# Two graph-convolution layers followed by an LSTM over the node sequence

A Trainium2 kernel in raw Bass, and a series of changes to it. Each change is traced through the code, then its result is given.

The kernel turns the edge lists into an adjacency count matrix, `adj`, by one-hot matmuls in PSUM, normalises `x`, and runs two graph layers as gathers of `rows` over `adj` followed by dense matmuls. The result is added to `xr`, and the LSTM's gate inputs are computed and saved to `zx_kept`. The recurrence over the nodes is solved by twelve sweeps, in which the tensor engine, from the second on, computes the hidden-state product, the scalar engine applies the gates and the vector engine scans the cell state; a flag sends unconverged inputs to a step-by-step loop. Nearly all working data are views of one SBUF tensor, `arena`, whose ranges are reused by later stages. Explicit semaphores order the engines, with one `filled` and one `emptied` semaphore per PSUM bank.

## The inputs

The reference program's inputs, by name, type and shape:

~~~text
x: float32 [1250, 512]
src: int32 [20000]
dst: int32 [20000]
L0_gnn_fc_w: float32 [512, 512]
L0_gnn_fc_b: float32 [512]
L0_gnn_w1_1: float32 [512, 512]
L0_gnn_w2_1: float32 [512, 512]
L0_gnn_b_1: float32 [512]
L0_gnn_w1_2: float32 [512, 512]
L0_gnn_w2_2: float32 [512, 512]
L0_gnn_b_2: float32 [512]
L0_ffn_W_f: float32 [1024, 512]
L0_ffn_b_f: float32 [512]
L0_ffn_W_i: float32 [1024, 512]
L0_ffn_b_i: float32 [512]
L0_ffn_W_c: float32 [1024, 512]
L0_ffn_b_c: float32 [512]
L0_ffn_W_o: float32 [1024, 512]
L0_ffn_b_o: float32 [512]
~~~

## The kernel

This version passes the check below. Parts that the changes do not touch are left out, as marked.

~~~python
from contextlib import ExitStack
import math
import concourse.bass as bass
from concourse import mybir
F32 = mybir.dt.float32
BF16 = mybir.dt.bfloat16
I32 = mybir.dt.int32
I16 = mybir.dt.int16
ALU = mybir.AluOpType
ACT = mybir.ActivationFunctionType
AX = mybir.AxisListType
P = 128
BANKS = 8
BANK = 512
ALPHA = 0.1
LAMBDA = 1.0
EPS = 1e-5
def gnn_lstm_kernel(nc, x, src, dst, fc_w, fc_b, w1_1, w2_1, b_1, w1_2, w2_2, b_2,
                    W_f, b_f, W_i, b_i, W_c, b_c, W_o, b_o, out):
    N, D = x.shape
    E = src.shape[0]
    K = D // P
    R = 125
    T = N // R
    EP = E // (2 * R)
    G = 4 * K
    NBLK = [(a, min(BANK, N - a)) for a in range(0, N, BANK)]
    B = len(NBLK)
    PER = BANK // R
    CB = -(-T // PER)
    DEG_AT = (T - PER * (CB - 1)) * R
    HOT = T * R + P - R + 3
    assert T * R == N and EP * 2 * R == E and T % 2 == 0 and EP <= P and 2 * CB < BANKS
    with ExitStack() as ctx:
        def sb(name, shape, dt=F32):
            return ctx.enter_context(nc.sbuf_tensor(name, shape, dt))
        def sem(name):
            return ctx.enter_context(nc.semaphore(name))
        X_AT = 0
        ROWS_AT = X_AT + T * D
        GW_AT = ROWS_AT + T * D
        GNN_W_AT = GW_AT + 2 * K * D
        A_AT = GNN_W_AT + 4 * K * D
        COL_AT = A_AT + T * N
        NORM_AT = COL_AT + 3 * K * N
        SPLIT_AT = ROWS_AT + G * N
        WX_AT = SPLIT_AT + 3 * D
        XT_AT = WX_AT + G * D
        W_AT = XT_AT + K * N
        HALF = K * G * P // 2
        W_END = W_AT + 3 * HALF
        END = max(W_END, NORM_AT + N)
        arena_at = -(-nc.sbuf_base // 32) * 32
        arena = sb("arena", [P, END])
        def region(at, n, parts=P):
            return arena[0:parts, at:at + n]
        xr = region(X_AT, T * D, R).rearrange("p (t d) -> p t d", t=T)
        rows = region(ROWS_AT, T * D, R).rearrange("p (t d) -> p t d", t=T)
        fcw, fct = [region(GW_AT + n * K * D, K * D).rearrange("p (k d) -> p k d", k=K) for n in range(2)]
        w11, w21, w12, w22 = [region(GNN_W_AT + n * K * D, K * D).rearrange("p (k d) -> p k d", k=K)
                              for n in range(4)]
        adj = region(A_AT, T * N, R).rearrange("p (t n) -> p t n", t=T)
        colA, h0T, aggT = [region(COL_AT + n * K * N, K * N).rearrange("p (k n) -> p k n", k=K)
                           for n in range(3)]
        at = [COL_AT]
        def early(n, parts):
            at[0] += n
            assert at[0] <= NORM_AT
            return region(at[0] - n, n, parts)
        edge_i = [early(2 * R, EP).bitcast(I32) for s in range(2)]
        edge_f = [early(2 * R, EP) for s in range(2)]
        edge_c = early(4 * EP, R).rearrange("p (s h e) -> p s h e", s=2, h=2)
        iota = early(HOT // 2, R).bitcast(I16)
        hot_src = [early(HOT // 2, R).bitcast(BF16) for h in range(4)]
        hot_dst = [early((R + 1) // 2, R).bitcast(BF16)[:, 0:R] for h in range(4)]
        zeros = early(BANK // 2, R).bitcast(BF16)
        ones = early(P // 2, R).bitcast(BF16)
        block_at = early(T, EP)
        pair_up = early(1, EP)
        pair_down = early(1, EP)
        reach = early(2, EP)
        meets = early(2 * T, EP).rearrange("p (s t) -> p s t", s=2)
        keys = early(2 * T, EP).rearrange("p (s t) -> p s t", s=2)
        ends = early(2 * T, EP).rearrange("p (s t) -> p s t", s=2)
# ... lines 85 to 93 left out
        SLOTS = 3
        split = [region(SPLIT_AT + n * D, D) for n in range(SLOTS)]
        WIN = 418
        WINS = [(a, min(WIN, N - a) if a == 0 else 416) for a in (0, 418, 834)]
        assert sum(w for _, w in WINS) == N
        Q = len(WINS)
        U = Q * K
        OPN = K * (N + 2) // 2
        LIVE = 3
# ... lines 103 to 113 left out
        norm_b = region(NORM_AT, N)
        zx_kept = nc.dram_tensor("zx_kept", [P, G * N], F32).ap()
        ident = sb("ident", [P, P])
        ones_f = sb("ones_f", [1, T])
        sums = sb("sums", [P, 2, T])
        minus_mean = sb("minus_mean", [P, T])
        norm_c = sb("norm_c", [P, T])
        bias_r = sb("bias_r", [3 * K + G, P])
        bias = sb("bias", [P, 3 * K + G])
        stats = sb("stats", [P, T, 6])
        mv = sb("mv", [P, T, 2])
        rstd = sb("rstd", [P, T])
        cell = sb("cell", [P, K])
# ... lines 127 to 136 left out
        ps = ctx.enter_context(nc.psum_tensor("ps", [P, BANKS, BANK], F32))
# ... lines 138 to 152 left out
        hot_ready = sem("hot_ready")
        sums_ready = sem("sums_ready")
        means_ready = sem("means_ready")
        squares_ready = sem("squares_ready")
        scale_ready = sem("scale_ready")
        degrees_ready = sem("degrees_ready")
        hot_used = sem("hot_used")
        counted = sem("counted")
        block_out = sem("block_out")
        filled = [sem(f"filled{b}") for b in range(BANKS)]
        emptied = [sem(f"emptied{b}") for b in range(BANKS)]
        chained = sem("chained")
        stat_ready = sem("stat_ready")
        var_ready = sem("var_ready")
        std_ready = sem("std_ready")
        root_ready = sem("root_ready")
        norm_ready = sem("norm_ready")
        cell_step = sem("cell_step")
        hT_ready = sem("hT_ready")
        folded = sem("folded")
        h_ready = sem("h_ready")
        gates_ready = sem("gates_ready")
        z_ready = sem("z_ready")
# ... lines 176 to 205 left out
        for name, c in counts.items():
            first[name] = at
            at += c
        def bank(stage, i):
            return ps[:, (first[stage] + i) % BANKS, :]
        def wait_filled(eng, stage, i):
            n = first[stage] + i
            eng.wait_ge(filled[n % BANKS], n // BANKS + 1)
        def wait_emptied(eng, stage, i):
            n = first[stage] + i
            eng.wait_ge(emptied[n % BANKS], n // BANKS + 1)
        def wait_bank(eng, stage, i):
            n = first[stage] + i
            if n >= BANKS:
                eng.wait_ge(emptied[n % BANKS], n // BANKS)
        def fill(ins, stage, i):
            ins.then_inc(filled[(first[stage] + i) % BANKS], 1)
        def empty(ins, stage, i):
            ins.then_inc(emptied[(first[stage] + i) % BANKS], 1)
        REST_LIMIT = 2.0 ** -5
        CHANGE_LIMIT = 2.0 ** -15
        class Sweep:
            def __init__(self, source, parts, keep, taken, to):
                self.source = source
                self.parts = parts
                self.keep = keep
                self.taken = taken
                self.to = to
        A, D_, E_ = 0, 2, 3
        def all_sweeps(eng, sweep, before=None):
            before = before or {}
            sweep(0, Sweep(None, (), False, (), 0))
            with eng.Fori(0, 2) as r:
                sweep(r * 2 + 1, Sweep(0, (0,), False, (), 1))
                sweep(r * 2 + 2, Sweep(1, (0,), False, (), 0))
            before.get(5, lambda: None)()
            sweep(5, Sweep(A, (0, 1, 2), True, (A,), 1))
            sweep(6, Sweep(1, (0,), False, (A,), 2))
            sweep(7, Sweep(2, (0,), False, (A,), 1))
            sweep(8, Sweep(1, (0,), False, (A,), D_))
            sweep(9, Sweep(D_, (0, 1), True, (A, D_), 1))
            before.get(10, lambda: None)()
            sweep(10, Sweep(1, (0,), False, (A, D_), E_))
            sweep(11, Sweep(E_, (0,), False, (A, D_, E_), None))
        block = ctx.enter_context(nc.Block())
        @block.sync
        def _(sp):
            for s, e in ((0, src), (1, dst)):
                sp.dma_start(edge_i[s], e.rearrange("(p t) -> p t", p=EP)).then_inc(edges_in, 16)
            sp.dma_start(xr, x.rearrange("(t p) d -> p t d", p=R)).then_inc(x_in, 16)
            at = 0
            for b in (fc_b, b_1, b_2, b_f, b_i, b_o, b_c):
                sp.dma_start(bias_r[at:at + K, :], b.rearrange("(k p) -> k p", p=P)).then_inc(bias_in, 16)
                at += K
            for to, w in ((fcw, fc_w), (w11, w1_1), (w21, w2_1), (w12, w1_2), (w22, w2_2)):
                sp.dma_start(to, w.rearrange("(k p) d -> p k d", p=P)).then_inc(w_in, 16)
            for i in range(K * B - BANKS, K * B):
                wait_emptied(sp, "agg2", i)
            for g, w in enumerate((W_f, W_i, W_o, W_c)):
                sp.dma_start(wx[:, :, g, :], w[0:D, :].rearrange("(k p) d -> p k d", p=P)).then_inc(wx_in, 16)
            for i in range(K * B - BANKS, K * B):
                wait_emptied(sp, "res2", i)
            for n in range(K * 4):
                k, g = n // 4, n % 4
                if n >= SLOTS:
                    sp.wait_ge(low_ready, n - SLOTS + 1)
                sp.dma_start(split[n % SLOTS], (W_f, W_i, W_o, W_c)[g][D + k * P:D + (k + 1) * P, :])\
                    .then_inc(piece_in[n % SLOTS], 16)
            for i in range(G * B - BANKS, G * B):
                wait_emptied(sp, "z", i)
            sp.dma_start(zx_kept, region(ROWS_AT, G * N)).then_inc(zx_saved, 16)
            sp.wait_ge(zx_saved, 16)
            sp.wait_ge(flag_ready, 1)
            with sp.If(sp.value_load(flag[0:1, 0:1], min_val=0, max_val=1) != 0):
                sp.dma_start(region(ROWS_AT, G * N), zx_kept).then_inc(zx_back, 16)
                for g, w in enumerate((W_f, W_i, W_o, W_c)):
                    sp.dma_start(wh[:, :, g, :], w[D:2 * D, :].rearrange("(k p) d -> p k d", p=P)).then_inc(wh_in, 16)
            out_v = out.rearrange("(t p) d -> p t d", p=R)
            for t in range(T):
                wait_emptied(sp, "out", t)
                sp.dma_start(out_v[:, t, :], xr[:, t, :]).then_inc(stored, 16)
            sp.wait_ge(stored, 16 * T)
        @block.gpsimd
        def _(pool):
            nc.gpsimd.memset(ident[:, :], 0.0).then_inc(consts, 1)
            nc.gpsimd.iota(iota, [[1, HOT]], base=0, channel_multiplier=0).then_inc(consts, 1)
            for to, pattern, base, step in ((block_at, [[R, T]], 0, 0), (pair_up, [[0, 1]], 1, 1),
                                            (pair_down, [[0, 1]], EP, -1)):
                nc.gpsimd.iota(to, pattern, base=base, channel_multiplier=step,
                               allow_small_or_imprecise_dtypes=True).then_inc(consts, 1)
            nc.gpsimd.memset(ones_f[:, :], 1.0).then_inc(consts, 1)
            nc.gpsimd.memset(ones, 1.0).then_inc(consts, 1)
            pool.wait_ge(consts, 7)
            nc.gpsimd.affine_select(out=ident[:, :], in_=ident[:, :], compare_op=ALU.not_equal, fill=1.0,
                                    base=0, pattern=[[-1, P]], channel_multiplier=1).then_inc(consts, 1)
            pool.wait_ge(keys_ready, 2)
            nc.gpsimd.partition_all_reduce(ends[:, :, :], keys[:, :, :], EP, bass.bass_isa.ReduceOp.max)\
                .then_inc(ends_ready, 1)
            pool.wait_ge(sums_ready, T)
            nc.gpsimd.tensor_scalar(minus_mean[0:R, :], sums[0:R, 0, :], -1.0 / D, 0.0, ALU.mult, ALU.add)\
                .then_inc(means_ready, 1)
            pool.wait_ge(squares_ready, T)
            nc.gpsimd.tensor_scalar(rstd[0:R, :], sums[0:R, 1, :], 1.0 / D, EPS, ALU.mult, ALU.add)\
                .then_inc(var_ready, 1)
            def sweep(s, sw):
                for i in range(U + 1):
                    if i < U:
                        g = gate[i % LIVE][:, :, 0:WINS[i // K][1]]
                        pool.wait_ge(unit_gated, s * (2 * U) + (2 * i + 2))
                        nc.gpsimd.tensor_tensor(g[:, 1, :], g[:, 1, :], g[:, 3, :], ALU.mult).then_inc(ig_ready, 1)
                    if i >= 1:
                        a, w = WINS[(i - 1) // K]
                        j = (i - 1) % K
                        g = gate[(i - 1) % LIVE][:, :, 0:w]
                        pool.wait_ge(tanh_ready, s * U + i)
                        if sw.to is None:
                            nc.gpsimd.tensor_tensor(hT[:, j, a:a + w], g[:, 2, :], g[:, 3, :], ALU.mult)\
                                .then_inc(state_out, 1)
                            pool.wait_ge(state_out, i)
                            nc.gpsimd.tensor_tensor(g[:, 2, :], hT[:, j, a:a + w], oper[A][:, j, 1 + a:1 + a + w],
                                                    ALU.subtract).then_inc(hidden_ready, 1)
                            continue
                        if sw.taken:
                            h, done = g[:, 2, :], hidden_ready
                        else:
                            h, done = oper[sw.to][:, j, 1 + a:1 + a + w], oper_ready
                        nc.gpsimd.tensor_tensor(h, g[:, 2, :], g[:, 3, :], ALU.mult).then_inc(done, 1)
            pool.wait_ge(started, 3)
            all_sweeps(pool, sweep)
        @block.tensor
        def _(pe):
            pe.wait_ge(consts, 8)
            pe.wait_ge(edges_f, 2)
            for s in range(2):
                for h in range(2):
                    mm = nc.tensor.transpose(ps[0:R, BANKS - 1, (2 * s + h) * EP:(2 * s + h + 1) * EP],
                                             edge_f[s][:, h * R:(h + 1) * R], ident[0:EP, 0:EP])
            mm.then_inc(edges_turned, 1)
            pe.wait_ge(zeros_ready, 1)
            pe.wait_ge(spans_ready, 1)
            with pe.Fori(0, T // 2) as np_:
                for half in range(2):
                    n = np_ * 2 + half
                    count = pe.value_load(spans[0:1, 1, bass.ds(n, 1)], min_val=1, max_val=EP // 2)
                    base = pe.value_load(spans[0:1, 2, bass.ds(n, 1)], min_val=0, max_val=T * EP)
                    pe.wait_ge(block_out, n + 1)
                    for b in range(CB):
                        nc.tensor.matmul(ps[:, CB * half + b, 0:DEG_AT + R if b == CB - 1 else PER * R],
                                         zeros[:, 0:P], zeros[:, 0:DEG_AT + R if b == CB - 1 else PER * R],
                                         start=True, stop=False, skip_group_check=True)
                    nc.tensor.nop()
                    with pe.Fori(0, count) as i:
                        for k in range(4):
# ... lines 359 to 361 left out
                            for m in range(T):
                                mm = nc.tensor.matmul(ps[:, CB * half + m // PER, m % PER * R:(m % PER + 1) * R],
                                                      hot_src[k][:, m * R:m * R + P], hot_dst[k],
                                                      start=False, stop=False, skip_group_check=True)
                            mm.then_inc(hot_used, 1)
                    nc.tensor.matmul(ps[:, CB * half, 0:1], zeros[:, 0:P], zeros[:, 0:1],
                                     start=False, stop=True, skip_group_check=True).then_inc(counted, 1)
            pe.wait_ge(block_out, T + 2)
            pe.wait_ge(bias_in, 16 * 7)
# ... lines 371 to 378 left out
            def to_columns(stage):
                for t in range(T):
                    wait_bank(pe, stage, t)
                    for k in range(K):
                        mm = nc.tensor.transpose(bank(stage, t)[:, k * R:(k + 1) * R],
                                                 rows[:, t, k * P:(k + 1) * P], ident[0:R, 0:R])
                    fill(mm, stage, t)
            def to_rows(stage, cols, ready):
                for i in ready:
                    wait_emptied(pe, *i)
                for t in range(T):
                    wait_bank(pe, stage, t)
                    for k in range(K):
                        mm = nc.tensor.transpose(bank(stage, t)[0:R, k * P:(k + 1) * P],
                                                 cols[:, k, t * R:(t + 1) * R], ident[:, :])
                    fill(mm, stage, t)
            def dense(stage, pairs):
                for f in range(K):
                    for n, (a, w) in enumerate(NBLK):
                        wait_bank(pe, stage, f * B + n)
                        for j, (wt, cols) in enumerate(pairs):
                            for k in range(K):
                                mm = nc.tensor.matmul(bank(stage, f * B + n)[:, 0:w], wt[:, k, f * P:(f + 1) * P],
                                                      cols[:, k, a:a + w], start=(j + k == 0),
                                                      stop=(j == len(pairs) - 1 and k == K - 1))
                        fill(mm, stage, f * B + n)
            def gather(stage, before):
                for i in range(T):
                    wait_emptied(pe, before, i)
                for f in range(K):
                    for n, (a, w) in enumerate(NBLK):
                        wait_bank(pe, stage, f * B + n)
                        for s in range(T):
                            mm = nc.tensor.matmul(bank(stage, f * B + n)[:, 0:w], rows[:, s, f * P:(f + 1) * P],
                                                  adj[:, s, a:a + w], start=(s == 0), stop=(s == T - 1))
                        fill(mm, stage, f * B + n)
            pe.wait_ge(ln_rows, T)
            to_columns("xT")
            wait_bank(pe, "norm", 0)
            pe.wait_ge(norm_ready, 1)
            for t in range(T):
                mm = nc.tensor.transpose(bank("norm", 0)[0:R, t:t + 1], norm_b[0:1, t * R:(t + 1) * R],
                                         ident[0:1, 0:1])
            fill(mm, "norm", 0)
            for t in range(T):
                wait_emptied(pe, "xT", t)
            dense("h0", [(fct, colA)])
            to_rows("h0r", h0T, [("h0", i) for i in range(K * B)])
            gather("agg1", "h0r")
            pe.wait_ge(folded, 4 * (1 + K))
            for i in range(K * B):
                wait_emptied(pe, "agg1", i)
            dense("res1", [(w11, aggT), (w21, h0T)])
            to_rows("res1r", colA, [("res1", i) for i in range(K * B)])
            gather("agg2", "res1r")
# ... lines 434 to 442 left out
            for g in range(G):
                for n, (a, w) in enumerate(NBLK):
# ... lines 445 to 449 left out
                    fill(mm, "z", g * B + n)
            def sweep(s, sw):
                for i in range(U if sw.parts else 0):
                    a, w = WINS[i // K]
                    j = i % K
                    if j == 0:
                        pe.wait_ge(oper_ready, s * U + (i + K - U))
                    pe.wait_ge(z_added, s * U + (i + 1 - U))
                    for q in range(4):
                        for n, part in enumerate(sw.parts):
                            for k in range(K):
                                mm = nc.tensor.matmul(ps[:, 4 * (j % 2) + q, 0:w],
                                                      w_part[part][:, k, q, j * P:(j + 1) * P],
                                                      oper[sw.source][:, k, a:a + w], start=(n + k == 0),
                                                      stop=(n == len(sw.parts) - 1 and k == K - 1))
                    mm.then_inc(unit_summed, 1)
            pe.wait_ge(low_ready, 4 * K)
            pe.wait_ge(started, 3)
            for i in range(G * B - BANKS, G * B):
                wait_emptied(pe, "z", i)
            all_sweeps(pe, sweep, {10: lambda: pe.wait_ge(started, 4)})
            pe.wait_ge(worst_ready, 1)
            nc.tensor.transpose(ps[0:1, 0, 0:P], worst[:, 0:1], ident[:, :]).then_inc(worst_turned, 1)
            pe.wait_ge(flag_ready, 1)
            with pe.If(pe.value_load(flag[0:1, 0:1], min_val=0, max_val=1) != 0):
                pe.wait_ge(wh_in, 16 * 4)
                with pe.Fori(0, N) as t:
                    pe.wait_ge(h_ready, t + 2)
                    for g in range(G):
                        for k in range(K):
                            mm = nc.tensor.matmul(ps[:, 0, g:g + 1], wh[:, k, g // K, (g % K) * P:(g % K + 1) * P],
                                                  h_now[:, k:k + 1], start=(k == 0), stop=(k == K - 1))
                    mm.then_inc(gates_ready, 1)
                pe.wait_ge(hT_ready, N)
            to_rows("out", hT, [])
        @block.scalar
        def _(act):
            def roots(n):
                act.wait_ge(var_ready, n)
                nc.scalar.activation(rstd[0:R, :], rstd[0:R, :], ACT.Sqrt).then_inc(std_ready, 1)
            def columns_out(stage, to, func, b):
                for f in range(K):
                    for n, (a, w) in enumerate(NBLK):
                        wait_filled(act, stage, f * B + n)
                        empty(nc.scalar.activation(to[:, f, a:a + w], bank(stage, f * B + n)[:, 0:w], func,
                                                   bias=bias[:, b + f:b + f + 1]), stage, f * B + n)
            act.wait_ge(x_in, 16)
            for t in range(T):
                nc.scalar.activation(rows[:, t, :], xr[:, t, :], ACT.Identity, accum_out=sums[0:R, 0, t:t + 1])\
                    .then_inc(sums_ready, 1)
            act.wait_ge(means_ready, 1)
            act.wait_ge(sums_ready, T)
            for t in range(T):
                nc.scalar.activation(rows[:, t, :], xr[:, t, :], ACT.Square, bias=minus_mean[0:R, t:t + 1],
                                     accum_out=sums[0:R, 1, t:t + 1]).then_inc(squares_ready, 1)
            roots(1)
            with act.Fori(0, T // 2) as np_:
                for half in range(2):
                    n = np_ * 2 + half
                    act.wait_ge(counted, n + 1)
# ... lines 510 to 516 left out
            for t in range(T):
                nc.scalar.activation(rows[:, t, :], xr[:, t, :], ACT.Identity, bias=minus_mean[0:R, t:t + 1],
                                     scale=rstd[0:R, t:t + 1]).then_inc(ln_rows, 1)
            act.wait_ge(degrees_ready, 1)
            nc.scalar.activation(norm_b, norm_b, ACT.Sqrt).then_inc(root_ready, 1)
            wait_emptied(act, "bias", 0)
            columns_out("h0", h0T, ACT.Identity, 0)
            columns_out("res1", colA, ACT.Relu, K)
# ... lines 525 to 544 left out
            def squared(l):
                g = gate[l % LIVE][:, :, 0:WINS[l // K][1]]
                act.wait_ge(rest_taken, l + 1)
                nc.scalar.activation(g[:, 3, :], g[:, 2, :], ACT.Square, accum_out=change[:, 0, l:l + 1])
                nc.scalar.activation(g[:, 1, :], g[:, 0, :], ACT.Square, accum_out=change[:, 1, l:l + 1])\
                    .then_inc(oper_ready, 1)
            def sweep(s, sw):
                for i in range(U + 1):
                    if i < U:
                        a, w = WINS[i // K]
                        g = gate[i % LIVE][:, :, 0:w]
                        if sw.parts:
                            act.wait_ge(z_added, s * U + (i + 3 - U))
                        elif i >= LIVE:
                            act.wait_ge(oper_ready, i - LIVE + 1)
                        if sw.keep:
                            act.wait_ge(oper_ready, s * U + (i - LIVE + 1))
                        z = g if sw.parts and not sw.keep else z4[:, :, i % K, a:a + w]
                        nc.scalar.activation(g[:, 0:3, :], z[:, 0:3, :], ACT.Sigmoid).then_inc(unit_gated, 1)
                        nc.scalar.activation(g[:, 3, :], z[:, 3, :], ACT.Tanh).then_inc(unit_gated, 1)
                    if i >= 1:
                        w = WINS[(i - 1) // K][1]
                        act.wait_ge(cells_ready, s * U + i)
                        nc.scalar.activation(gate[(i - 1) % LIVE][:, 3, 0:w], cells[:, (i - 1) % K, 0:w],
                                             ACT.Tanh).then_inc(tanh_ready, 1)
                    if i >= 2 and sw.to is None:
                        squared(i - 2)
                if sw.to is None:
                    squared(U - 1)
# ... lines 574 to 586 left out
        def _(dve):
            link_n = [0]
            def link(ins):
                link_n[0] += 1
                ins.then_inc(chained, 1)
                dve.wait_ge(chained, link_n[0])
            def normalize(n):
                for t in range(T):
                    nc.vector.bn_stats(stats[0:R, t, :], xr[:, t, :]).then_inc(stat_ready, 1)
                dve.wait_ge(stat_ready, T)
                for t in range(T):
                    ins = nc.vector.bn_aggr(mv[0:R, t, :], stats[0:R, t, :])
                link(ins)
                nc.vector.tensor_scalar(rstd[0:R, :], mv[0:R, :, 1], EPS, None, ALU.add).then_inc(var_ready, 1)
                dve.wait_ge(std_ready, n)
                link(nc.vector.reciprocal(rstd[0:R, :], rstd[0:R, :]))
                for t in range(T):
                    nc.vector.tensor_scalar(rows[:, t, :], xr[:, t, :], mv[0:R, t, 0:1], rstd[0:R, t:t + 1],
                                            ALU.subtract, ALU.mult).then_inc(ln_rows, 1)
            def rows_out(stage):
                for t in range(T):
                    wait_filled(dve, stage, t)
                    empty(nc.vector.tensor_scalar(rows[:, t, :], bank(stage, t)[0:R, :], norm_c[0:R, t:t + 1],
                                                  None, ALU.mult), stage, t)
            def sums_out(stage):
                for f in range(K):
                    for n, (a, w) in enumerate(NBLK):
                        wait_filled(dve, stage, f * B + n)
                        empty(nc.vector.scalar_tensor_tensor(
                            out=aggT[:, f, a:a + w], in0=bank(stage, f * B + n)[:, 0:w], scalar=1.0 - ALPHA,
                            in1=norm_b[:, a:a + w], op0=ALU.mult, op1=ALU.mult), stage, f * B + n)
# ... lines 618 to 627 left out
            link(nc.vector.tensor_reduce(reach[:, 1:2], edge_f[1], AX.X, ALU.max))
            dve.wait_ge(consts, 7)
            nc.vector.tensor_scalar(meets[:, 0, :], block_at, reach[:, 1:2], None, ALU.is_le)
            link(nc.vector.tensor_scalar(meets[:, 1, :], block_at, float(R - 1), reach[:, 0:1], ALU.add, ALU.is_ge))
            link(nc.vector.tensor_tensor(meets[:, 0, :], meets[:, 0, :], meets[:, 1, :], ALU.mult))
            nc.vector.tensor_scalar(keys[:, 0, :], meets[:, 0, :], pair_up, None, ALU.mult).then_inc(keys_ready, 1)
            nc.vector.tensor_scalar(keys[:, 1, :], meets[:, 0, :], pair_down, None, ALU.mult).then_inc(keys_ready, 1)
            dve.wait_ge(edges_turned, 1)
            nc.vector.tensor_copy(edge_c.rearrange("p s h e -> p (s h e)"),
                                  ps[0:R, BANKS - 1, 0:4 * EP]).then_inc(edges_ready, 1)
            dve.wait_ge(ends_ready, 1)
            link(nc.vector.tensor_scalar(ends[0:1, 0, :], ends[0:1, 0, :], 1.0, None, ALU.max))
# ... lines 640 to 650 left out
            link(nc.vector.tensor_tensor(span[:, 2, :], meets[0:1, 0, :], span[:, 1, :], ALU.subtract))
            nc.vector.tensor_copy(spans[:, :, :], span[:, :, :]).then_inc(spans_ready, 1)
            dve.wait_ge(edges_ready, 1)
            dve.wait_ge(spans_ready, 1)
# ... lines 655 to 667 left out
            dve.wait_ge(std_ready, 1)
            nc.vector.reciprocal(rstd[0:R, :], rstd[0:R, :]).then_inc(scale_ready, 1)
            dve.wait_ge(scale_ready, 1)
            nc.vector.tensor_tensor(minus_mean[0:R, :], minus_mean[0:R, :], rstd[0:R, :], ALU.mult)\
                .then_inc(scale_ready, 1)
            dve.wait_ge(block_out, T + 2)
            nc.vector.tensor_scalar(norm_b, norm_b, 1.0, None, ALU.max).then_inc(degrees_ready, 1)
            wait_filled(dve, "bias", 0)
            empty(nc.vector.tensor_copy(bias[:, :], bank("bias", 0)[:, 0:3 * K + G]), "bias", 0)
            for o in range(K):
                wait_filled(dve, "fct", o)
                empty(nc.vector.tensor_copy(fct[:, :, o * P:(o + 1) * P],
                                            bank("fct", o).rearrange("p (k d) -> p k d", k=K)), "fct", o)
            dve.wait_ge(root_ready, 1)
            nc.vector.reciprocal(norm_b, norm_b).then_inc(norm_ready, 1)
            for t in range(T):
                wait_filled(dve, "xT", t)
# ... lines 685 to 692 left out
            for layer, pair in ((1, (w11, w21)), (2, (w12, w22))):
                beta = math.log(LAMBDA / layer + 1.0)
                for w, c in zip(pair, (1.0, ALPHA)):
                    nc.vector.tensor_scalar(w, w, c * beta, None, ALU.mult).then_inc(folded, 1)
                    n += 1
                    dve.wait_ge(folded, n)
                    for k in range(K):
                        d = w[:, k, k * P:(k + 1) * P]
                        nc.vector.scalar_tensor_tensor(out=d, in0=ident[:, :], scalar=c * (1.0 - beta), in1=d,
                                                       op0=ALU.mult, op1=ALU.add).then_inc(folded, 1)
                        n += 1
            dve.wait_ge(norm_ready, 1)
            rows_out("h0r")
            sums_out("agg1")
            rows_out("res1r")
            sums_out("agg2")
            for t in range(T):
                wait_filled(dve, "res2r", t)
                empty(nc.vector.tensor_tensor(xr[:, t, :], xr[:, t, :], bank("res2r", t)[0:R, :], ALU.add),
                      "res2r", t)
            for t in range(T):
# ... lines 714 to 716 left out
            for g in range(1, G, 2):
                for n, (a, w) in enumerate(NBLK):
# ... lines 719 to 722 left out
                    if m < 4 * K:
                        dve.wait_ge(high_ready, m + 1)
                        nc.vector.tensor_tensor(split[m % SLOTS], split[m % SLOTS],
                                                w_part[0][:, m // 4, m % 4, :], ALU.subtract).then_inc(rest_ready, 1)
                    if 1 <= m <= 4 * K:
                        l = m - 1
                        dve.wait_ge(mid_ready, m)
                        nc.vector.tensor_tensor(w_part[2][:, l // 4, l % 4, :], split[l % SLOTS],
                                                w_part[1][:, l // 4, l % 4, :], ALU.subtract).then_inc(low_ready, 1)
                    m += 1
            for i in range(G * B - BANKS, G * B):
                wait_emptied(dve, "z", i)
            dve.wait_ge(low_ready, 4 * K)
            for o in range(3):
                nc.vector.memset(oper[o][:, :, 0:1], 0.0).then_inc(started, 1)
            for n in range(2):
                nc.vector.memset(change[:, n, :], 0.0).then_inc(z_added, 1)
            diffs = [0]
            def sweep(s, sw):
                for i in range(U + 2):
                    if i < U and sw.parts:
                        a, w = WINS[i // K]
                        half = 4 * (i % K % 2)
                        z = z4[:, :, i % K, a:a + w]
                        dve.wait_ge(oper_ready, s * U + (i - LIVE + 1))
                        dve.wait_ge(unit_summed, s * U + (i + 1 - U))
                        nc.vector.tensor_tensor(z if sw.keep else gate[i % LIVE][:, :, 0:w], z,
                                                ps[:, half:half + 4, 0:w], ALU.add).then_inc(z_added, 1)
                    if 1 <= i <= U:
                        l = i - 1
                        w, j = WINS[l // K][1], l % K
                        g = gate[l % LIVE][:, :, 0:w]
                        last = WINS[l // K - 1][1]
                        dve.wait_ge(ig_ready, s * U + (l + 1))
                        if l >= K:
                            dve.wait_ge(tanh_ready, s * U + (l - K + 1))
                            dve.wait_ge(cells_ready, s * U + (l - K + 1))
                        nc.vector.tensor_tensor_scan(cells[:, j, 0:w], g[:, 0, :], g[:, 1, :],
                                                     0.0 if l < K else cells[:, j, last - 1:last],
                                                     ALU.mult, ALU.add).then_inc(cells_ready, 1)
                    if i >= 2 and sw.taken:
                        l = i - 2
                        a, w = WINS[l // K]
                        j = l % K
                        g = gate[l % LIVE][:, 2, 0:w]
                        dve.wait_ge(hidden_ready, (s - 5) * U + (l + 1))
                        if sw.to is None:
                            r = gate[l % LIVE][:, 0, 0:w]
                            nc.vector.tensor_tensor(r, g, oper[D_][:, j, 1 + a:1 + a + w], ALU.subtract)\
                                .then_inc(diff_step, 1)
                            diffs[0] += 1
                            dve.wait_ge(diff_step, diffs[0])
                            nc.vector.tensor_tensor(r, r, oper[E_][:, j, 1 + a:1 + a + w], ALU.subtract)\
                                .then_inc(rest_taken, 1)
                            continue
                        for n, o in enumerate(sw.taken):
                            final = n == len(sw.taken) - 1
                            if n:
                                dve.wait_ge(diff_step, diffs[0])
                            ins = nc.vector.tensor_tensor(oper[sw.to][:, j, 1 + a:1 + a + w] if final else g, g,
                                                          oper[o][:, j, 1 + a:1 + a + w], ALU.subtract)
                            ins.then_inc(oper_ready if final else diff_step, 1)
                            diffs[0] += int(not final)
            def zero_e():
                nc.vector.memset(oper[E_][:, :, 0:1], 0.0).then_inc(started, 1)
            all_sweeps(dve, sweep, {5: lambda: dve.wait_ge(zx_saved, 16), 10: zero_e})
            dve.wait_ge(oper_ready, 12 * U)
            for n in range(2):
                nc.vector.tensor_reduce(worst[:, n:n + 1], change[:, n, :], AX.X, ALU.max).then_inc(diff_step, 1)
            diffs[0] += 2
            dve.wait_ge(diff_step, diffs[0])
            nc.vector.tensor_scalar(worst[:, :], worst[:, :], 1.0 / CHANGE_LIMIT ** 2, None, ALU.mult).then_inc(diff_step, 1)
            diffs[0] += 1
            dve.wait_ge(diff_step, diffs[0])
            nc.vector.scalar_tensor_tensor(out=worst[:, 0:1], in0=worst[:, 0:1], scalar=(CHANGE_LIMIT / REST_LIMIT) ** 2,
                                           in1=worst[:, 1:2], op0=ALU.mult, op1=ALU.max).then_inc(worst_ready, 1)
            dve.wait_ge(worst_turned, 1)
            nc.vector.tensor_reduce(far[:, :], ps[0:1, 0, 0:P], AX.X, ALU.max).then_inc(diff_step, 1)
# ... lines 801 to 826 left out
_INS = ["x", "src", "dst", "L0_gnn_fc_w", "L0_gnn_fc_b", "L0_gnn_w1_1", "L0_gnn_w2_1", "L0_gnn_b_1",
        "L0_gnn_w1_2", "L0_gnn_w2_2", "L0_gnn_b_2", "L0_ffn_W_f", "L0_ffn_b_f", "L0_ffn_W_i", "L0_ffn_b_i",
        "L0_ffn_W_c", "L0_ffn_b_c", "L0_ffn_W_o", "L0_ffn_b_o"]
def kernel(**inputs):
# ... lines 831 to 836 left out
    for name in _INS:
        a = np.ascontiguousarray(inputs[name])
        arrays[f"in_{name}"] = a
        args.append(nc.dram_tensor(f"in_{name}", a.shape, mb.dt.from_np(a.dtype), kind="ExternalInput").ap())
    out = nc.dram_tensor("out_0", inputs["x"].shape, mb.dt.float32, kind="ExternalOutput").ap()
# ... lines 842 to 844 left out
~~~

## The check

Each version is built for the chip and then run in the instruction-level simulator with its race detector on. The run must end, and the outputs must be finite and agree with the reference within bounds. A version can fail by a data race (a PSUM bank conflict among them), a semaphore race, a deadlock, NaN or inf, wrong values, a read of memory that it has not written, or a refusal by the build. The simulator fills memory that was never written with NaN and refuses most reads of bytes that still belong to an earlier tile.

## Change 1, to the kernel above

~~~diff
--- before.py
+++ after.py
@@ -3,6 +3,7 @@
 import concourse.bass as bass
 from concourse import mybir
 F32 = mybir.dt.float32
+F32R = mybir.dt.float32r
 BF16 = mybir.dt.bfloat16
 I32 = mybir.dt.int32
 I16 = mybir.dt.int16
@@ -39,7 +40,7 @@
         X_AT = 0
         ROWS_AT = X_AT + T * D
         GW_AT = ROWS_AT + T * D
-        GNN_W_AT = GW_AT + 2 * K * D
+        GNN_W_AT = GW_AT + T * D
         A_AT = GNN_W_AT + 4 * K * D
         COL_AT = A_AT + T * N
         NORM_AT = COL_AT + 3 * K * N
@@ -56,12 +57,18 @@
             return arena[0:parts, at:at + n]
         xr = region(X_AT, T * D, R).rearrange("p (t d) -> p t d", t=T)
         rows = region(ROWS_AT, T * D, R).rearrange("p (t d) -> p t d", t=T)
+        rows_lo = region(GW_AT, T * D, R).rearrange("p (t d) -> p t d", t=T)
         fcw, fct = [region(GW_AT + n * K * D, K * D).rearrange("p (k d) -> p k d", k=K) for n in range(2)]
         w11, w21, w12, w22 = [region(GNN_W_AT + n * K * D, K * D).rearrange("p (k d) -> p k d", k=K)
                               for n in range(4)]
         adj = region(A_AT, T * N, R).rearrange("p (t n) -> p t n", t=T)
         colA, h0T, aggT = [region(COL_AT + n * K * N, K * N).rearrange("p (k n) -> p k n", k=K)
                            for n in range(3)]
+        def rounded(name, at, n):
+            t = nc.alloc_sbuf_tensor_at(name, [R, T * n], F32R, offset=arena_at + 4 * at)
+            return t[:, :].rearrange("p (t d) -> p t d", t=T)
+        rows_r, rows_lo_r, adj_r = [rounded(*a) for a in (("rows_r", ROWS_AT, D), ("rows_lo_r", GW_AT, D),
+                                                          ("adj_r", A_AT, N))]
         at = [COL_AT]
         def early(n, parts):
             at[0] += n
@@ -117,6 +124,8 @@
         ones_f = sb("ones_f", [1, T])
         sums = sb("sums", [P, 2, T])
         minus_mean = sb("minus_mean", [P, T])
+        many = sb("many", [P, 1])
+        many_flag = sb("many_flag", [1, 1], I32)
         norm_c = sb("norm_c", [P, T])
         bias_r = sb("bias_r", [3 * K + G, P])
         bias = sb("bias", [P, 3 * K + G])
@@ -156,6 +165,7 @@
         squares_ready = sem("squares_ready")
         scale_ready = sem("scale_ready")
         degrees_ready = sem("degrees_ready")
+        many_ready = sem("many_ready")
         hot_used = sem("hot_used")
         counted = sem("counted")
         block_out = sem("block_out")
@@ -166,6 +176,7 @@
         var_ready = sem("var_ready")
         std_ready = sem("std_ready")
         root_ready = sem("root_ready")
+        rests_ready = sem("rests_ready")
         norm_ready = sem("norm_ready")
         cell_step = sem("cell_step")
         hT_ready = sem("hT_ready")
@@ -405,12 +416,20 @@
             def gather(stage, before):
                 for i in range(T):
                     wait_emptied(pe, before, i)
+                pe.wait_ge(rests_ready, T * (1 if stage == "agg1" else 2))
+                with pe.If(pe.value_load(many_flag[0:1, 0:1], min_val=0, max_val=1) != 0):
+                    gather_parts(stage, ((rows, adj), (rows_lo, adj)))
+                with pe.Else():
+                    gather_parts(stage, ((rows_r, adj_r), (rows_lo_r, adj_r)))
+            def gather_parts(stage, parts):
                 for f in range(K):
                     for n, (a, w) in enumerate(NBLK):
                         wait_bank(pe, stage, f * B + n)
-                        for s in range(T):
-                            mm = nc.tensor.matmul(bank(stage, f * B + n)[:, 0:w], rows[:, s, f * P:(f + 1) * P],
-                                                  adj[:, s, a:a + w], start=(s == 0), stop=(s == T - 1))
+                        for j, (r, counts_) in enumerate(parts):
+                            for s in range(T):
+                                mm = nc.tensor.matmul(bank(stage, f * B + n)[:, 0:w], r[:, s, f * P:(f + 1) * P],
+                                                      counts_[:, s, a:a + w], start=(j + s == 0),
+                                                      stop=(j == 1 and s == T - 1))
                         fill(mm, stage, f * B + n)
             pe.wait_ge(ln_rows, T)
             to_columns("xT")
@@ -424,6 +443,7 @@
                 wait_emptied(pe, "xT", t)
             dense("h0", [(fct, colA)])
             to_rows("h0r", h0T, [("h0", i) for i in range(K * B)])
+            pe.wait_ge(many_ready, 1)
             gather("agg1", "h0r")
             pe.wait_ge(folded, 4 * (1 + K))
             for i in range(K * B):
@@ -603,11 +623,15 @@
                 for t in range(T):
                     nc.vector.tensor_scalar(rows[:, t, :], xr[:, t, :], mv[0:R, t, 0:1], rstd[0:R, t:t + 1],
                                             ALU.subtract, ALU.mult).then_inc(ln_rows, 1)
-            def rows_out(stage):
+            def rows_out(stage, n):
                 for t in range(T):
                     wait_filled(dve, stage, t)
-                    empty(nc.vector.tensor_scalar(rows[:, t, :], bank(stage, t)[0:R, :], norm_c[0:R, t:t + 1],
-                                                  None, ALU.mult), stage, t)
+                    nc.vector.tensor_scalar(rows_r[:, t, :], bank(stage, t)[0:R, :], norm_c[0:R, t:t + 1],
+                                            None, ALU.mult).then_inc(rests_ready, 1)
+                    dve.wait_ge(rests_ready, n * T + t + 1)
+                    empty(nc.vector.scalar_tensor_tensor(out=rows_lo_r[:, t, :], in0=bank(stage, t)[0:R, :],
+                                                         scalar=norm_c[0:R, t:t + 1], in1=rows_r[:, t, :],
+                                                         op0=ALU.mult, op1=ALU.subtract), stage, t)
             def sums_out(stage):
                 for f in range(K):
                     for n, (a, w) in enumerate(NBLK):
@@ -671,6 +695,8 @@
             nc.vector.tensor_tensor(minus_mean[0:R, :], minus_mean[0:R, :], rstd[0:R, :], ALU.mult)\
                 .then_inc(scale_ready, 1)
             dve.wait_ge(block_out, T + 2)
+            link(nc.vector.tensor_reduce(many[:, :], norm_b, AX.X, ALU.max))
+            nc.vector.tensor_scalar(many_flag[:, :], many[0:1, :], 4096.0, None, ALU.is_gt).then_inc(many_ready, 1)
             nc.vector.tensor_scalar(norm_b, norm_b, 1.0, None, ALU.max).then_inc(degrees_ready, 1)
             wait_filled(dve, "bias", 0)
             empty(nc.vector.tensor_copy(bias[:, :], bank("bias", 0)[:, 0:3 * K + G]), "bias", 0)
@@ -702,9 +728,9 @@
                                                        op0=ALU.mult, op1=ALU.add).then_inc(folded, 1)
                         n += 1
             dve.wait_ge(norm_ready, 1)
-            rows_out("h0r")
+            rows_out("h0r", 0)
             sums_out("agg1")
-            rows_out("res1r")
+            rows_out("res1r", 1)
             sums_out("agg2")
             for t in range(T):
                 wait_filled(dve, "res2r", t)
~~~

The change splits each gathered row into a float32r part, `rows_r`, and a remainder, `rows_lo_r`, and has `gather` choose by `many_flag` between float32 and float32r matmuls over both. Two things are to be checked: whether all writers of the bytes read through `rows_r`, `rows_lo_r` and `adj_r` meet the build's rule for float32r operands, and whether `rows_lo_r` is written only after the last read of `fct`.

On the vector engine `rows_out` writes through `rows_r` and `rows_lo_r`, two `F32R` tensors that `alloc_sbuf_tensor_at` lays over bytes of `arena`. `adj_r` is a third, at `A_AT`. Its name is new and no line of the diff has it as an output; the counts there are stored under `adj`, a view of `arena`. Two of the three operands have a float32r writer, and `adj_r` has none.

The last reader of `fct` is `dense("h0", [(fct, colA)])`. The "h0r" transposes follow it on the tensor engine, whose matmuls complete in program order by the Trainium skill's PSUM page, so `wait_filled(dve, stage, t)` covers those reads. This place holds.

In `gather("agg1", "h0r")` ten increments of `rests_ready` meet the wait. The Else arm's first matmul takes `rows_r`, then `adj_r`, whose bytes still belong to `arena`; the read is refused. The If arm, reached only above 4096 edges on a node, hides a second fault: `rows` over bytes written as `rows_r`. On the chip an operand is a start address with steps and names no owner; the rule that refuses this read is the simulator's.

Verdict: it reads memory that it has not written, or goes out of bounds.

Result: the version read memory that it had not written, or went out of bounds.

~~~text
RuntimeError: Attempt to read data for sbuf tensor adj_r_51 (id: 9) accessed memory that's potentially conflicting with
  - arena (line 37, 
~~~

## Change 2, to the kernel above

~~~diff
--- before.py
+++ after.py
@@ -39,7 +39,7 @@
         X_AT = 0
         ROWS_AT = X_AT + T * D
         GW_AT = ROWS_AT + T * D
-        GNN_W_AT = GW_AT + 2 * K * D
+        GNN_W_AT = GW_AT + T * D
         A_AT = GNN_W_AT + 4 * K * D
         COL_AT = A_AT + T * N
         NORM_AT = COL_AT + 3 * K * N
~~~

The change reserves `T * D` instead of `2 * K * D` columns at `GW_AT`, which moves the GNN weights, `adj`, the column buffers and `norm_b` within `arena`. Two things are to be checked: whether the moved regions share no live bytes with the later regions laid out from `ROWS_AT`, and whether `arena`, with its new `END`, fits in SBUF beside the other tensors.

With N = 1250, T = 10, D = 512 and K = 4 the reservation grows from 4096 to 5120 columns. The GNN weights now start at 15360, `adj` at 23552, `colA` at 36052 and `norm_b` at 51052. The later regions stay: z at 5120–25120, `split` and `wx` up to 34848, xT up to 39848, the weight parts up to 52136. Each still covers the same buffers as before; xT, for one, already lay over `adj`'s last 180 columns and over `colA`. The sweep buffers, placed by lines left out, are written after the "z" stage, when no printed line reads a moved buffer. The `wx` loads wait until the "agg2" banks are emptied, `split` until "res2" is. Matmuls complete in program order (the Trainium skill, PSUM page), so a filled "z" bank proves `rows` and `adj` read. The first weight piece, 256 columns at 39848, met `colA`'s tail in the passing kernel already; now five successive pieces do, behind the same order. No shared byte is live.

`END` is max(52136, 51052 + 1250) = 52302 columns, or 209208 bytes, 664 more than before. Of about 208 KiB usable, about 3,600 bytes remain. The printed `sb` shapes take 1712, and the rest are not printed, but their uses show small shapes, such as 24 columns for `change` and 2 for `worst`. The tensors fit.

Verdict: it passes the check.

Result: the version passed the check.

## Change 3, on top of change 2

~~~diff
--- before.py
+++ after.py
@@ -3,6 +3,7 @@
 import concourse.bass as bass
 from concourse import mybir
 F32 = mybir.dt.float32
+F32R = mybir.dt.float32r
 BF16 = mybir.dt.bfloat16
 I32 = mybir.dt.int32
 I16 = mybir.dt.int16
@@ -56,12 +57,18 @@
             return arena[0:parts, at:at + n]
         xr = region(X_AT, T * D, R).rearrange("p (t d) -> p t d", t=T)
         rows = region(ROWS_AT, T * D, R).rearrange("p (t d) -> p t d", t=T)
+        rows_lo = region(GW_AT, T * D, R).rearrange("p (t d) -> p t d", t=T)
         fcw, fct = [region(GW_AT + n * K * D, K * D).rearrange("p (k d) -> p k d", k=K) for n in range(2)]
         w11, w21, w12, w22 = [region(GNN_W_AT + n * K * D, K * D).rearrange("p (k d) -> p k d", k=K)
                               for n in range(4)]
         adj = region(A_AT, T * N, R).rearrange("p (t n) -> p t n", t=T)
         colA, h0T, aggT = [region(COL_AT + n * K * N, K * N).rearrange("p (k n) -> p k n", k=K)
                            for n in range(3)]
+        def rounded(name, at, n):
+            t = nc.alloc_sbuf_tensor_at(name, [R, T * n], F32R, offset=arena_at + 4 * at)
+            return t[:, :].rearrange("p (t d) -> p t d", t=T)
+        rows_r, rows_lo_r, adj_r = [rounded(*a) for a in (("rows_r", ROWS_AT, D), ("rows_lo_r", GW_AT, D),
+                                                          ("adj_r", A_AT, N))]
         at = [COL_AT]
         def early(n, parts):
             at[0] += n
@@ -75,6 +82,7 @@
         hot_dst = [early((R + 1) // 2, R).bitcast(BF16)[:, 0:R] for h in range(4)]
         zeros = early(BANK // 2, R).bitcast(BF16)
         ones = early(P // 2, R).bitcast(BF16)
+        squares = early(D, R)
         block_at = early(T, EP)
         pair_up = early(1, EP)
         pair_down = early(1, EP)
@@ -117,6 +125,8 @@
         ones_f = sb("ones_f", [1, T])
         sums = sb("sums", [P, 2, T])
         minus_mean = sb("minus_mean", [P, T])
+        many = sb("many", [P, 1])
+        many_flag = sb("many_flag", [1, 1], I32)
         norm_c = sb("norm_c", [P, T])
         bias_r = sb("bias_r", [3 * K + G, P])
         bias = sb("bias", [P, 3 * K + G])
@@ -156,6 +166,7 @@
         squares_ready = sem("squares_ready")
         scale_ready = sem("scale_ready")
         degrees_ready = sem("degrees_ready")
+        many_ready = sem("many_ready")
         hot_used = sem("hot_used")
         counted = sem("counted")
         block_out = sem("block_out")
@@ -166,6 +177,7 @@
         var_ready = sem("var_ready")
         std_ready = sem("std_ready")
         root_ready = sem("root_ready")
+        rests_ready = sem("rests_ready")
         norm_ready = sem("norm_ready")
         cell_step = sem("cell_step")
         hT_ready = sem("hT_ready")
@@ -405,12 +417,20 @@
             def gather(stage, before):
                 for i in range(T):
                     wait_emptied(pe, before, i)
+                pe.wait_ge(rests_ready, T * (1 if stage == "agg1" else 2))
+                with pe.If(pe.value_load(many_flag[0:1, 0:1], min_val=0, max_val=1) != 0):
+                    gather_parts(stage, ((rows, adj), (rows_lo, adj)))
+                with pe.Else():
+                    gather_parts(stage, ((rows_r, adj_r), (rows_lo_r, adj_r)))
+            def gather_parts(stage, parts):
                 for f in range(K):
                     for n, (a, w) in enumerate(NBLK):
                         wait_bank(pe, stage, f * B + n)
-                        for s in range(T):
-                            mm = nc.tensor.matmul(bank(stage, f * B + n)[:, 0:w], rows[:, s, f * P:(f + 1) * P],
-                                                  adj[:, s, a:a + w], start=(s == 0), stop=(s == T - 1))
+                        for j, (r, counts_) in enumerate(parts):
+                            for s in range(T):
+                                mm = nc.tensor.matmul(bank(stage, f * B + n)[:, 0:w], r[:, s, f * P:(f + 1) * P],
+                                                      counts_[:, s, a:a + w], start=(j + s == 0),
+                                                      stop=(j == 1 and s == T - 1))
                         fill(mm, stage, f * B + n)
             pe.wait_ge(ln_rows, T)
             to_columns("xT")
@@ -424,6 +444,7 @@
                 wait_emptied(pe, "xT", t)
             dense("h0", [(fct, colA)])
             to_rows("h0r", h0T, [("h0", i) for i in range(K * B)])
+            pe.wait_ge(many_ready, 1)
             gather("agg1", "h0r")
             pe.wait_ge(folded, 4 * (1 + K))
             for i in range(K * B):
@@ -495,12 +516,12 @@
                                                    bias=bias[:, b + f:b + f + 1]), stage, f * B + n)
             act.wait_ge(x_in, 16)
             for t in range(T):
-                nc.scalar.activation(rows[:, t, :], xr[:, t, :], ACT.Identity, accum_out=sums[0:R, 0, t:t + 1])\
+                nc.scalar.activation(squares, xr[:, t, :], ACT.Identity, accum_out=sums[0:R, 0, t:t + 1])\
                     .then_inc(sums_ready, 1)
             act.wait_ge(means_ready, 1)
             act.wait_ge(sums_ready, T)
             for t in range(T):
-                nc.scalar.activation(rows[:, t, :], xr[:, t, :], ACT.Square, bias=minus_mean[0:R, t:t + 1],
+                nc.scalar.activation(squares, xr[:, t, :], ACT.Square, bias=minus_mean[0:R, t:t + 1],
                                      accum_out=sums[0:R, 1, t:t + 1]).then_inc(squares_ready, 1)
             roots(1)
             with act.Fori(0, T // 2) as np_:
~~~

The change has `gather` read the rows through `rows_r` and `rows_lo_r`, or in float32 through `rows` and `rows_lo`, by `many_flag`, and sends the statistics activations' elementwise output to `squares`. Two things are to be checked: whether successive activations may write the single buffer `squares` with the ordering given, and whether the writers of the bytes read through `adj_r` and `rows_r` satisfy the build's float32r rule.

The first loop issues ten activations, each with the same 512-column `squares` as elementwise output and its own column of `sums` as accumulator. In the version it starts from, `rows[:, t, :]` gave ten disjoint outputs. The only wait before the loop is `act.wait_ge(x_in, 16)`; `act.wait_ge(sums_ready, T)` stands after it. The Trainium skill's ScalarE page states that back-to-back ACTIVATEs overlap, so queue order alone does not show the write for t = 0 finished when the activation for t = 1 starts. The second activation's write to `squares` is unordered against the first: a data race. The Square loop repeats it. No printed line reads `squares`, so the sums on a chip would be unharmed; the detector's rule is what breaks.

`rows_r`, `rows_lo_r` and `adj_r` have no writer under those names: `rows_out` is unchanged and still writes `rows`. Nor does any line raise `many_ready` or set `many_flag`, so the tensor engine would stop at `pe.wait_ge(many_ready, 1)` before any such read, which is a second fault. That wait stands behind `to_columns("xT")`, which takes the `rows` that the scalar engine writes after all twenty statistics activations. The race is met first.

Verdict: it fails with a data race.

Result: the version failed with a data race.

~~~text
RaceCondition: Single-core race (core 0)
WRITE(arena) without proper synchronization with prior op WRITE(arena) which is Activation instruction #1, but this WRITE is only synchronized with Activation instructions through #0.
Prior Instruction I-5631 : ACT Activation wait:S[x_in]>=16 out=[dt.float32@arena_set+41084:[[52302, 125], [1, 512]], dt.float32@sums_set:[[20, 125], [1, 1]]] in=[dt.float32@arena_set:[[52302, 125], [1, 512]], 0, 1, 0] func=ActivationFunctionType.Identity  update:S[sums_ready]++1
Current Instruction I-5632 : ACT Activation out=[dt.float32@arena_set+41084:[[52302, 125], [1, 512]], dt.float32@sums_set+1:[[20, 125], [1, 1]]] in=[dt.float32@arena_set+512:[[52302, 125], [1, 512]], 0, 1, 0] func=ActivationFunctionType.Identity  update:S[sums_ready]++1
~~~
